# A change to a kernel

A Trainium2 kernel in raw Bass. Each change is traced through the code before it is run; then its result is given, and at the end why.

## The inputs

From the reference program:

~~~python
kernel_name = 'mk_conv_attn_hybrid_d4_conv_nchw512_r4_17d616'
~~~

The reference program's inputs, by name, type and shape:

~~~text
x: float32 [8, 128, 16, 16]
L0_conv_Wb: float32 [16, 128]
L0_conv_Wc: float32 [16, 128]
L0_conv_Wd: float32 [128, 128]
L0_conv_gamma: float32 [1]
L1_conv_W_qkv: float32 [384, 128]
L1_conv_b_qkv: float32 [384]
L1_conv_W_proj: float32 [128, 128]
L1_conv_b_proj: float32 [128]
L2_ffn_Wg: float32 [128, 8]
L2_ffn_W1: float32 [8, 128, 512]
L2_ffn_b1: float32 [8, 512]
L2_ffn_W2: float32 [8, 512, 128]
L2_ffn_b2: float32 [8, 128]
L3_attn_rope_cos: float32 [512, 16]
L3_attn_rope_sin: float32 [512, 16]
L3_attn_W_q: float32 [128, 128]
L3_attn_W_k: float32 [128, 128]
L3_attn_W_v: float32 [128, 128]
L3_attn_W_o: float32 [128, 128]
L3_attn_q_norm_w: float32 [16]
L3_attn_k_norm_w: float32 [16]
L3_ffn_router: float32 [128, 8]
L3_ffn_shared_gate: float32 [128, 64]
L3_ffn_shared_up: float32 [128, 64]
L3_ffn_shared_down: float32 [64, 128]
L3_ffn_W_gate: float32 [8, 128, 64]
L3_ffn_W_up: float32 [8, 128, 64]
L3_ffn_W_down: float32 [8, 64, 128]
~~~

## The kernel

This version passes the check below. Parts that the changes do not touch are left out, as marked.

~~~python
from contextlib import ExitStack
import concourse.bass as bass
from concourse import mybir
from concourse.alu_op_type import AluOpType as ALU
F32 = mybir.dt.float32
BF16 = mybir.dt.bfloat16
I32 = mybir.dt.int32
U32 = mybir.dt.uint32
ACT = mybir.ActivationFunctionType
AX = mybir.AxisListType
P = 128
IMAGES = 8
N = 256
TOKENS = IMAGES * N
GROUPS = 4
W = TOKENS // GROUPS
TILES = W // P
PAIR = W // N
NT = N // P
HEADS, HD = 8, 16
SLOTS = 4
EXPERTS = 8
FF = 512
FT = EXPERTS * FF // P
EH = 64
WIN = 32
KEYS = WIN + P
NO_KEY = -1.0e30
class Signal:
    def __init__(self, sem, per, ahead):
        self.sem, self.per, self.ahead = sem, per, per if ahead else 0
    def after(self, turn, count=None):
        return turn * self.per + self.ahead + (self.per if count is None else count)
    def before(self, turn):
        return turn * self.per + self.ahead
class Chain:
    def __init__(self, eng, sem, idle=None):
        self.eng, self.sem, self.idle, self.count, self.base = eng, sem, idle, 0, 0
    def turn(self, i, steps):
        self.base, self.count = i * steps, 0
    def __call__(self, ins):
        ins.then_inc(self.sem, 1)
        self.count += 1
        self.eng.wait_ge(self.sem, self.base + self.count)
        if self.idle is not None:
            self.eng.sem_inc(self.idle, 1)
    def ended(self, steps):
        assert self.count == steps, f"a turn has {self.count} linked steps, not {steps}"
def kernel_body(nc, A, out):
    with ExitStack() as ctx:
        def sb(name, shape, dt=F32):
            return ctx.enter_context(nc.sbuf_tensor(name, shape, dt))
        def sem(name):
            return ctx.enter_context(nc.semaphore(name))
        def signal(name, per, ahead=False):
            return Signal(sem(name), per, ahead)
        bank = [ctx.enter_context(nc.psum_tensor(f"bank{k}", [P, 512], F32)) for k in range(8)]
        R = sb("R", [P, TOKENS])
        XN_C = sb("XN_C", [P, TOKENS])
        XN_T = sb("XN_T", [P, TOKENS])
        R_C = sb("R_C", [P, TOKENS])
# ... lines 62 to 130 left out
        X = A["x"].rearrange("b c h w -> c b (h w)")
        OUT = out.rearrange("b c h w -> c b (h w)")
        def hold(eng):
            eng.sem_inc(idle, 1)
        def rsqrt(on, link, a, n, fused=True):
            y, v, t = rstd[:, a:a + n], var[:, a:a + n], ntmp[:, a:a + n]
            link(on.tensor_scalar(y.bitcast(I32), v.bitcast(I32), -0.5, float(0x5F3759DF), ALU.mult, ALU.add))
            for _ in range(3):
                link(on.tensor_tensor(t, y, y, ALU.mult))
                if fused:
                    link(on.scalar_tensor_tensor(t, t, -0.5, v, ALU.mult, ALU.mult))
                    link(on.scalar_tensor_tensor(y, t, 1.5, y, ALU.add, ALU.mult))
                else:
                    link(on.tensor_tensor(t, t, v, ALU.mult))
                    link(on.tensor_scalar(t, t, -0.5, 1.5, ALU.mult, ALU.add))
                    link(on.tensor_tensor(y, t, y, ALU.mult))
        RSQRT, RSQRT_POOL = 10, 13
# ... lines 148 to 162 left out
        NORM = 3 + RSQRT
# ... lines 164 to 167 left out
        with nc.Block() as block:
# ... lines 169 to 233 left out
            def _(pe):
                pe.wait_ge(s_ident, 1)
                pe.wait_ge(w_raw, 9 * 16)
                pe.wait_ge(s_zero, 2)
                for n in range(5):
                    nc.tensor.transpose(bank[n][:, 0:P], wraw[:, n, :], ident[:, :]).then_inc(s_wT, 1)
                nc.tensor.transpose(bank[6][:, 0:P], wraw[:, 6, :], ident[:, :]).then_inc(s_wT, 1)
                pe.wait_ge(s_wp, 1)
                nc.tensor.transpose(bank[6][:, P:2 * P], bias_rows[:, :], ident[:, :]).then_inc(s_wT, 1)
                for half in range(2):
                    nc.tensor.transpose(bank[5][:, half * P:(half + 1) * P], Wp_raw[:, half, :], ident[:, :]).then_inc(s_wT, 1)
            @block.vector
            def _(dve):
# ... lines 247 to 270 left out
                H = HD // 2
# ... lines 272 to 285 left out
        with nc.Block() as block:
            @block.sync
            def _(sp):
                with sp.Fori(0, GROUPS) as i:
                    sp.wait_ge(ps_d.sem, ps_d.before(i))
                    sp.dma_start(xs[:, :].rearrange("p (b n) -> p b n", n=N), X[:, bass.ds(i * PAIR, PAIR), :]).then_inc(x_in.sem, 16)
# ... lines 292 to 345 left out
                    act.wait_ge(ps_q.sem, ps_q.after(i, 2))
                    nc.scalar.copy(k_s[:, :], bank[2][0:16, :]).then_inc(a_st.sem, 1)
                    act.wait_ge(ps_d.sem, ps_d.after(i))
                    nc.scalar.copy(v_s[:, :, :].rearrange("p t c -> p (t c)"), bank[3][:, :]).then_inc(a_st.sem, 1)
                    for b in range(PAIR):
                        act.wait_ge(s_nm.sem, s_nm.after(i, b + 1))
                        for t in range(NT):
                            nc.scalar.activation(E_s[:, b, t, 0:N], bank[4 + b][:, t * N:(t + 1) * N], ACT.Exp,
                                                 bias=negmax[:, b, 0, t:t + 1],
                                                 accum_out=rowsum[:, b, 0, t:t + 1]).then_inc(s_E.sem, 1)
            @block.vector
            def _(dve):
                link = Chain(dve, s_link)
                STEPS = 9 + RSQRT
                dve.sem_inc(s_done.sem, s_done.ahead)
                with dve.Fori(0, GROUPS) as i:
                    link.turn(i, STEPS)
                    for b in range(PAIR):
                        dve.wait_ge(s_S.sem, s_S.after(i, b + 1))
                        nc.vector.tensor_reduce(negmax[:, b, 0, :], bank[4 + b][:, :].rearrange("p (t k) -> p t k", t=NT),
                                                AX.X, ALU.max, negate=True).then_inc(s_nm.sem, 1)
                    for b in range(PAIR):
                        dve.wait_ge(s_ET.sem, s_ET.after(i, b + 1))
                        nc.vector.tensor_copy(ET_s[:, b, :, :].rearrange("p k n -> p (k n)"), bank[6 + b][:, :]).then_inc(s_ETs.sem, 1)
                    dve.wait_ge(s_E.sem, s_E.after(i))
                    link(nc.vector.reciprocal(rinv[:, :, 0, :], rowsum[:, :, 0, :]))
                    link(nc.vector.tensor_scalar(rinv[:, :, 0, :], rinv[:, :, 0, :], gamma_all[:, :], None, ALU.mult))
                    for b in range(PAIR):
                        dve.wait_ge(s_O.sem, s_O.after(i, b + 1))
                        for t in range(NT):
                            a = (b * NT + t) * P
                            ins = nc.vector.scalar_tensor_tensor(r_s[:, a:a + P], bank[b][:, t * P:(t + 1) * P],
                                                                 rinv[:, b, 0, t:t + 1], xT_s[:, a:a + P], ALU.mult, ALU.add)
                    ins.then_inc(s_r.sem, 1)
                    dve.wait_ge(s_r.sem, s_r.after(i))
                    link(nc.vector.tensor_tensor(R[:, bass.ds(i * W, W)].rearrange("p (t c) -> p t c", c=P),
                                                 r_s[:, :].rearrange("p (t c) -> p t c", c=P),
                                                 bp_all[:, None, :].broadcast_to([P, TILES, P]), ALU.add))
                    dve.wait_ge(s_rc.sem, s_rc.after(i))
                    for b in range(PAIR):
                        ins = nc.vector.bn_stats(stats[:, b, :], bank[2][:, b * N:(b + 1) * N])
                    link(ins)
                    hold(dve)
                    for b in range(PAIR):
                        ins = nc.vector.bn_aggr(mm_s[:, b, :], stats[:, b, :])
                    link(ins)
                    link(nc.vector.tensor_tensor(ntmp[:, 0:PAIR], mm_s[:, :, 0], mm_s[:, :, 0], ALU.mult))
                    nc.vector.tensor_tensor(mm_s[:, :, 1], mm_s[:, :, 1], ntmp[:, 0:PAIR], ALU.add).then_inc(s_mm.sem, 1)
                    dve.wait_ge(s_gm.sem, s_gm.after(i))
                    link(nc.vector.tensor_copy(gm[:, :, :].rearrange("p b m -> p (b m)"), bank[3][:, 0:2 * PAIR]))
                    link(nc.vector.tensor_tensor(ntmp[:, 0:PAIR], gm[:, :, 0], gm[:, :, 0], ALU.mult))
                    link(nc.vector.scalar_tensor_tensor(var[:, 0:PAIR], gm[:, :, 1], 1e-5, ntmp[:, 0:PAIR],
                                                        ALU.add, ALU.subtract))
                    rsqrt(nc.vector, link, 0, PAIR)
                    for b in range(PAIR):
                        ins = nc.vector.tensor_scalar(XN_C[:, bass.ds(i * W + b * N, N)], bank[2][:, b * N:(b + 1) * N],
                                                      gm[:, b, 0:1], rstd[:, b:b + 1], ALU.subtract, ALU.mult)
                    ins.then_inc(s_done.sem, 1)
                    link.ended(STEPS)
        PARTS = 3
        BLOCKS_Q = (0, 0, 0, 1, 1, 1, 2, 2)
        BLOCKS_K = (0, 1, 2, 0, 1, 2, 0, 1)
        STACK_DMAS = len(BLOCKS_Q) + 3
        qk_dram = nc.dram_tensor("qk_parts", (IMAGES, 2, PARTS, P, N), BF16, kind="Internal").ap()
        vall = ctx.enter_context(nc.sbuf_tensor("vall", [P, TOKENS], F32))
        v_pad = ctx.enter_context(nc.sbuf_tensor("v_pad", [P, PAIR, NT, HEADS, 32], F32))
        stack = ctx.enter_context(nc.sbuf_tensor("stack", [P, PAIR, 2, HEADS, N], BF16))
        prep1 = ctx.enter_context(ExitStack())
        xs2 = prep1.enter_context(nc.sbuf_tensor("xs2", [P, 2, W], F32))
        qk_f = prep1.enter_context(nc.sbuf_tensor("qk_f", [P, 2, 2, W], F32))
        parts = prep1.enter_context(nc.sbuf_tensor("parts", [P, 2, PARTS, 2, W], BF16))
        def write_parts(sp, parts, g, b, part, done):
            for kind in range(2):
                sp.dma_start(qk_dram[bass.ds(g * PAIR, PAIR), kind, part, :, :].rearrange("b p n -> p b n"),
                             parts[:, b, part, kind, :].rearrange("p (b n) -> p b n", n=N)).then_inc(done.sem, 16)
        def read_stack(sp, image, b, done):
            rows = [qk_dram[image, kind, :, :, :].rearrange("o a (d h) n -> (o a d) (h n)", h=HEADS) for kind in range(2)]
            for n, part in enumerate(BLOCKS_Q):
                sp.dma_start(stack[n * HD:(n + 1) * HD, b, 0, :, :].rearrange("p h n -> p (h n)"),
                             rows[0][part * HD:(part + 1) * HD, :]).then_inc(done.sem, 16)
            for n, count in ((0, 3), (3, 3), (6, 2)):
                sp.dma_start(stack[n * HD:(n + count) * HD, b, 1, :, :].rearrange("p h n -> p (h n)"),
                             rows[1][0:count * HD, :]).then_inc(done.sem, 16)
        xs_in = [signal(f"l1_xs_in{b}", 16) for b in range(2)]
        p_q, p_v, a_qk, v_st = signal("l1_qk", 2 * 2), signal("l1_v", 2, True), signal("l1_qk_stored", 2, True), signal("l1_v_stored", 2, True)
        s_c1, s_r1, s_c2, s_c3 = (signal("l1_part1", 2), signal("l1_rest1", 2), signal("l1_part2", 2),
                                  signal("l1_part3", 2, True))
        s_out = [signal(f"l1_parts_in_dram{b}", 6 * 16, True) for b in range(2)]
        s_vpad = sem("v_pads_set")
        qk_in = [signal(f"l1_stack_in{b}", STACK_DMAS * 16) for b in range(PAIR)]
        with nc.Block() as block:
            @block.sync
            def _(sp):
                for b in range(2):
                    sp.sem_inc(s_out[b].sem, s_out[b].ahead)
                for i in range(GROUPS // 2):
                    for b in range(2):
                        sp.wait_ge(p_v.sem, p_v.after(i, b - 1))
                        sp.dma_start(xs2[:, b, :], XN_C[:, bass.ds((i * 2 + b) * W, W)]).then_inc(xs_in[b].sem, 16)
                    if i == 1:
                        sp.wait_ge(s_out[0].sem, s_out[0].after(0))
                        read_stack(sp, bass.ds(0, 1), 0, qk_in[0])
                    for b in range(2):
                        sp.wait_ge(s_c1.sem, s_c1.after(i, b + 1))
                        write_parts(sp, parts, i * 2 + b, b, 0, s_out[b])
                        sp.wait_ge(s_c2.sem, s_c2.after(i, b + 1))
                        write_parts(sp, parts, i * 2 + b, b, 1, s_out[b])
                        sp.wait_ge(s_c3.sem, s_c3.after(i, b + 1))
                        write_parts(sp, parts, i * 2 + b, b, 2, s_out[b])
                for b in range(2):
                    sp.wait_ge(s_out[b].sem, s_out[b].after(GROUPS // 2 - 1))
            @block.tensor
            def _(pe):
                pe.sem_inc(p_v.sem, p_v.ahead)
                with pe.Fori(0, GROUPS // 2) as i:
                    for b in range(2):
                        pe.wait_ge(xs_in[b].sem, xs_in[b].after(i))
                        pe.wait_ge(a_qk.sem, a_qk.after(i, b - 1))
                        for kind in range(2):
                            nc.tensor.matmul(bank[3 * b + kind][:, :], Wqk1[:, kind, :], xs2[:, b, :],
                                             start=True, stop=True).then_inc(p_q.sem, 1)
                        pe.wait_ge(v_st.sem, v_st.after(i, b - 1))
                        for t in range(TILES):
                            ins = nc.tensor.matmul(bank[3 * b + 2][:, t * P:(t + 1) * P], xs2[:, b, t * P:(t + 1) * P],
                                                   WvT[:, :], start=True, stop=True)
                        ins.then_inc(p_v.sem, 1)
            @block.scalar
            def _(act):
                act.sem_inc(a_qk.sem, a_qk.ahead)
                with act.Fori(0, GROUPS // 2) as i:
                    for b in range(2):
                        act.wait_ge(s_c3.sem, s_c3.after(i, b - 1))
                        for kind in range(2):
                            act.wait_ge(p_q.sem, p_q.after(i, 2 * b + kind + 1))
                            ins = nc.scalar.activation(qk_f[:, b, kind, :], bank[3 * b + kind][:, :], ACT.Identity,
                                                       bias=bqk[:, kind:kind + 1], scale=HD ** -0.5 if kind == 0 else 1.0)
                        ins.then_inc(a_qk.sem, 1)
                        act.wait_ge(s_out[b].sem, s_out[b].before(i))
                        act.wait_ge(a_qk.sem, a_qk.after(i, b + 1))
                        nc.scalar.copy(parts[:, b, 0, :, :], qk_f[:, b, :, :]).then_inc(s_c1.sem, 1)
                    for b in range(2):
                        act.wait_ge(s_r1.sem, s_r1.after(i, b + 1))
                        nc.scalar.copy(parts[:, b, 1, :, :], qk_f[:, b, :, :]).then_inc(s_c2.sem, 1)
            @block.vector
            def _(dve):
                dve.sem_inc(s_c3.sem, s_c3.ahead)
                dve.sem_inc(v_st.sem, v_st.ahead)
                with dve.Fori(0, GROUPS // 2) as i:
                    for b in range(2):
                        dve.wait_ge(p_v.sem, p_v.after(i, b + 1))
                        nc.vector.tensor_tensor(vall[:, bass.ds((i * 2 + b) * W, W)].rearrange("p (t c) -> p t c", c=P),
                                                bank[3 * b + 2][:, :].rearrange("p (t c) -> p t c", c=P),
                                                bv_all[:, None, :].broadcast_to([P, TILES, P]), ALU.add).then_inc(v_st.sem, 1)
                        dve.wait_ge(s_c1.sem, s_c1.after(i, b + 1))
                        nc.vector.tensor_tensor(qk_f[:, b, :, :], qk_f[:, b, :, :], parts[:, b, 0, :, :], ALU.subtract).then_inc(s_r1.sem, 1)
                    for b in range(2):
                        dve.wait_ge(s_c2.sem, s_c2.after(i, b + 1))
                        nc.vector.tensor_tensor(parts[:, b, 2, :, :], qk_f[:, b, :, :], parts[:, b, 1, :, :], ALU.subtract).then_inc(s_c3.sem, 1)
            @block.gpsimd
            def _(pool):
                nc.gpsimd.memset(v_pad[:, :, :, :, :], 0.0).then_inc(s_vpad, 1)
                pool.wait_ge(s_vpad, 1)
        prep1.close()
        UNITS = PAIR * HEADS
        ET_LAG, PV_LAG = 2, 3
        ON_ACT = 4
        def exists(i, n):
            return n >= 0 or not (isinstance(i, int) and i == 0)
        STORE, SPREAD, SCALE, PROJECT, ADD, NORMALISE, TURN, KEEP = 3, 6, 7, 0, 1, 5, 5, 6
        def all_turns(eng, steps):
            for s in range(UNITS):
                steps(0, s, True)
            with eng.Fori(1, GROUPS) as i:
                for s in range(UNITS):
                    steps(i, s, True)
            for s in range(HEADS + KEEP + 1):
                steps(GROUPS, s, False)
        def attention(name, windowed, Wp, qk_in):
            s_v = signal(name + "_v_padded", PAIR)
            s_S, s_nm, s_E = signal(name + "_scores", UNITS, True), signal(name + "_negmax", UNITS), signal(name + "_exp", UNITS)
            s_ET, s_PV = signal(name + "_ET", UNITS), signal(name + "_PV", UNITS, True)
            s_ETs, s_ETa = signal(name + "_ET_stored", UNITS - UNITS // ON_ACT), signal(name + "_ET_stored_act", UNITS // ON_ACT)
            s_o, s_rx, s_rT, s_oT, s_y = (signal(name + "_o", PAIR), signal(name + "_rinv_spread", PAIR), signal(name + "_rinvT", PAIR),
                                          signal(name + "_oT", PAIR), signal(name + "_y", PAIR))
            s_ri, s_mv, s_rs = signal(name + "_rinv", PAIR), signal(name + "_moments", PAIR), signal(name + "_rstd", PAIR)
            s_xn, s_xT, s_kept, s_done = (signal(name + "_xn", PAIR), signal(name + "_xnT", PAIR), signal(name + "_xn_kept", PAIR, True),
                                          signal(name + "_done", PAIR))
            s_link, s_link_p = sem(name + "_steps"), sem(name + "_pool_steps")
            def stored(u):
                return (s_ETa, u // ON_ACT + 1) if u % ON_ACT == ON_ACT - 1 else (s_ETs, u + 1 - (u + 1) // ON_ACT)
            width = 2 * (KEYS if windowed else N)
            turned = 3 * P if windowed else 2 * N
            Ew = E_s[:, :, :, :].rearrange("p j t n -> p j (t n)")[:, :, 0:P + KEYS]
            with nc.Block() as block:
                @block.sync
                def _(sp):
                    read_stack(sp, bass.ds(1, 1), 1, qk_in[1])
                    with sp.Fori(1, GROUPS) as i:
                        for b in range(PAIR):
                            sp.wait_ge(s_S.sem, s_S.after(i, (b - 1) * HEADS))
                            read_stack(sp, bass.ds(i * PAIR + b, 1), b, qk_in[b])
                @block.tensor
                def _(pe):
                    pe.sem_inc(s_S.sem, s_S.ahead)
                    pe.sem_inc(s_PV.sem, s_PV.ahead)
                    def scores(i, u):
                        b, h, j = u // HEADS % PAIR, u % HEADS, u % SLOTS
                        if h == 0:
                            pe.wait_ge(qk_in[b].sem, qk_in[b].after(i))
                        if exists(i, u - SLOTS):
                            pe.wait_ge(s_E.sem, s_E.after(i, u - SLOTS + 1))
                        q, k = stack[:, b, 0, h, :], stack[:, b, 1, h, :]
                        if windowed:
                            nc.tensor.matmul(bank[j][:, 0:2 * KEYS], identb[:, :], bandb[:, :, :].rearrange("p t s -> p (t s)"),
                                             start=True, stop=False, skip_group_check=True)
                            nc.tensor.matmul(bank[j][:, WIN:KEYS], q[:, 0:P], k[:, 0:P],
                                             start=False, stop=False, skip_group_check=True)
                            nc.tensor.matmul(bank[j][:, KEYS:2 * KEYS], q[:, P:N], k[:, P - WIN:N],
                                             start=False, stop=True, skip_group_check=True).then_inc(s_S.sem, 1)
                        else:
                            for t in range(NT):
                                ins = nc.tensor.matmul(bank[j][:, t * N:(t + 1) * N], q[:, t * P:(t + 1) * P], k,
                                                       start=True, stop=True)
                            ins.then_inc(s_S.sem, 1)
                    def turn_exp(i, u):
                        pe.wait_ge(s_E.sem, s_E.after(i, u + 1))
                        if exists(i, u - 2):
                            of, count = stored(u - 2)
                            pe.wait_ge(of.sem, of.after(i, count))
                        if windowed:
                            for n, a in enumerate((0, P + WIN, WIN)):
                                ins = nc.tensor.transpose(bank[4 + u % 2][:, n * P:(n + 1) * P],
                                                          Ew[:, u % SLOTS, a:a + P], ident[:, :])
                        else:
                            for t in range(NT):
                                for kt in range(NT):
                                    ins = nc.tensor.transpose(bank[4 + u % 2][:, kt * N + t * P:kt * N + (t + 1) * P],
                                                              E_s[:, u % SLOTS, t, kt * P:(kt + 1) * P], ident[:, :])
                        ins.then_inc(s_ET.sem, 1)
                    def values(i, u):
                        image, b, h = u // HEADS, u // HEADS % PAIR, u % HEADS
                        of, count = stored(u)
                        pe.wait_ge(of.sem, of.after(i, count))
                        if h == 0:
                            pe.wait_ge(s_v.sem, s_v.after(i, image + 1))
                            if exists(i, image - 1):
                                pe.wait_ge(s_o.sem, s_o.after(i, image))
                        rows, at = slice(32 * (h % SLOTS), 32 * (h % SLOTS) + 32), h // SLOTS * N
                        if windowed:
                            for t in range(NT):
                                nc.tensor.matmul(bank[6][rows, at + t * P:at + (t + 1) * P], v_pad[:, b, t, h, :],
                                                 ET_s[:, u % SLOTS, 0, t * P:(t + 1) * P], start=True, stop=(t == 0),
                                                 skip_group_check=True)
                            nc.tensor.matmul(bank[6][rows, at + P:at + N], v_pad[P - WIN:P, b, 0, h, :],
                                             ET_s[P - WIN:P, u % SLOTS, 1, 0:P], start=False, stop=True,
                                             skip_group_check=True).then_inc(s_PV.sem, 1)
                        else:
                            for kt in range(NT):
                                ins = nc.tensor.matmul(bank[6][rows, at:at + N], v_pad[:, b, kt, h, :],
                                                       ET_s[:, u % SLOTS, kt, :], start=(kt == 0), stop=(kt == NT - 1))
                            ins.then_inc(s_PV.sem, 1)
                    def steps(i, s, new):
                        r, image = s % HEADS, s // HEADS - 1
                        if new:
                            scores(i, s)
                        if exists(i, s - ET_LAG) and (new or s < ET_LAG):
                            turn_exp(i, s - ET_LAG)
                        if exists(i, s - PV_LAG) and (new or s < PV_LAG):
                            values(i, s - PV_LAG)
                        if r == SPREAD and exists(i, image) and (new or image < 0):
                            pe.wait_ge(s_rx.sem, s_rx.after(i, image + 1))
                            if exists(i, image - 1):
                                pe.wait_ge(s_done.sem, s_done.after(i, image))
                            for half in range(2):
                                for t in range(NT):
                                    ins = nc.tensor.transpose(bank[7][:, half * N + t * P:half * N + (t + 1) * P],
                                                              rx[:, t, half, :], ident[:, :])
                            ins.then_inc(s_rT.sem, 1)
                        if r == PROJECT and exists(i, image - 1):
                            pe.wait_ge(s_oT.sem, s_oT.after(i, image))
                            for t in range(NT):
                                for half in range(2):
                                    ins = nc.tensor.matmul(bank[7][:, t * P:(t + 1) * P], oT[:, half, t * P:(t + 1) * P],
                                                           Wp[:, half, :], start=(half == 0), stop=(half == 1))
                            ins.then_inc(s_y.sem, 1)
                        if r == TURN and exists(i, image - 1):
                            pe.wait_ge(s_xn.sem, s_xn.after(i, image))
                            for t in range(NT):
                                a = (image - 1) % PAIR * N + t * P
                                ins = nc.tensor.transpose(bank[7][:, N + t * P:N + (t + 1) * P], xn_s[:, a:a + P], ident[:, :])
                            ins.then_inc(s_xT.sem, 1)
                    all_turns(pe, steps)
                @block.scalar
                def _(act):
                    def steps(i, s, new):
                        r, image = s % HEADS, s // HEADS - 1
                        if r == NORMALISE and exists(i, image - 1):
                            b = (image - 1) % PAIR
                            act.wait_ge(s_rs.sem, s_rs.after(i, image))
                            for t in range(b * NT, (b + 1) * NT):
                                ins = nc.scalar.activation(xn_s[:, t * P:(t + 1) * P], r_s[:, t * P:(t + 1) * P], ACT.Identity,
                                                           bias=shift[:, t:t + 1], scale=rstd[:, t:t + 1])
                            ins.then_inc(s_xn.sem, 1)
                        if r == KEEP and exists(i, image - 1):
                            act.wait_ge(s_xT.sem, s_xT.after(i, image))
                            hold(act)
                            nc.scalar.copy(XN_C[:, bass.ds(i * W + (image - 1) * N, N)], bank[7][:, N:2 * N]).then_inc(s_done.sem, 1)
                        if r == STORE and exists(i, image) and (new or image < 0):
                            if exists(i, image - 1):
                                act.wait_ge(s_oT.sem, s_oT.after(i, image))
                            act.wait_ge(s_PV.sem, s_PV.after(i, (image + 1) * HEADS))
                            nc.scalar.copy(o_raw[:, :, :].rearrange("p f n -> p (f n)"), bank[6][:, :]).then_inc(s_o.sem, 1)
                        if new:
                            act.wait_ge(s_nm.sem, s_nm.after(i, s + 1))
                            if exists(i, s - SLOTS):
                                act.wait_ge(s_ET.sem, s_ET.after(i, s - SLOTS + 1))
                            for t in range(NT):
                                if windowed:
                                    to, of = (Ew[:, s % SLOTS, 0:P], bank[s % SLOTS][:, WIN:KEYS]) if t == 0 else (
                                        Ew[:, s % SLOTS, P:P + KEYS], bank[s % SLOTS][:, KEYS:2 * KEYS])
                                else:
                                    to, of = E_s[:, s % SLOTS, t, :], bank[s % SLOTS][:, t * N:(t + 1) * N]
                                ins = nc.scalar.activation(to, of,
                                                           ACT.Exp, bias=negmax[:, s // HEADS, s % HEADS, t:t + 1],
                                                           accum_out=rowsum[:, s // HEADS, s % HEADS, t:t + 1])
                            ins.then_inc(s_E.sem, 1)
                        u = s - ET_LAG
                        if exists(i, u) and (new or u < 0) and u % ON_ACT == ON_ACT - 1:
                            act.wait_ge(s_ET.sem, s_ET.after(i, u + 1))
                            if exists(i, u - SLOTS):
                                act.wait_ge(s_PV.sem, s_PV.after(i, u - SLOTS + 1))
                            nc.scalar.copy(ET_s[:, u % SLOTS, :, :].rearrange("p k n -> p (k n)")[:, 0:turned],
                                           bank[4 + u % 2][:, 0:turned]).then_inc(s_ETa.sem, 1)
                    all_turns(act, steps)
                @block.vector
                def _(dve):
                    link = Chain(dve, s_link)
                    STEPS = 3
                    def steps(i, s, new):
                        r, image = s % HEADS, s // HEADS - 1
                        if new:
                            dve.wait_ge(s_S.sem, s_S.after(i, s + 1))
                            nc.vector.tensor_reduce(negmax[:, s // HEADS, s % HEADS, :],
                                                    bank[s % SLOTS][:, 0:width].rearrange("p (t k) -> p t k", t=NT),
                                                    AX.X, ALU.max, negate=True).then_inc(s_nm.sem, 1)
                        u = s - ET_LAG
                        if exists(i, u) and (new or u < 0) and u % ON_ACT != ON_ACT - 1:
                            dve.wait_ge(s_ET.sem, s_ET.after(i, u + 1))
                            if exists(i, u - SLOTS):
                                dve.wait_ge(s_PV.sem, s_PV.after(i, u - SLOTS + 1))
                            nc.vector.tensor_copy(ET_s[:, u % SLOTS, :, :].rearrange("p k n -> p (k n)")[:, 0:turned],
                                                  bank[4 + u % 2][:, 0:turned]).then_inc(s_ETs.sem, 1)
                        if r == STORE and exists(i, image) and (new or image < 0):
                            if exists(i, image - 1):
                                dve.wait_ge(s_rx.sem, s_rx.after(i, image))
                            dve.wait_ge(s_E.sem, s_E.after(i, (image + 1) * HEADS))
                            nc.vector.reciprocal(rinv[:, image % PAIR, :, :], rowsum[:, image % PAIR, :, :]).then_inc(s_ri.sem, 1)
                        if r == SCALE and exists(i, image) and (new or image < 0):
                            dve.wait_ge(s_rT.sem, s_rT.after(i, image + 1))
                            dve.wait_ge(s_o.sem, s_o.after(i, image + 1))
                            nc.vector.tensor_tensor(oT[:, :, :].rearrange("p f n -> p (f n)"), o_raw[:, :, :].rearrange("p f n -> p (f n)"),
                                                    bank[7][:, :], ALU.mult).then_inc(s_oT.sem, 1)
                        if r == ADD and exists(i, image - 1):
                            image -= 1
                            b = image % PAIR
                            link.turn(i * PAIR + image, STEPS)
                            dve.wait_ge(s_kept.sem, s_kept.after(i, image - 1))
                            dve.wait_ge(s_y.sem, s_y.after(i, image + 1))
                            link(nc.vector.tensor_tensor(r_s[:, b * N:(b + 1) * N], bank[7][:, 0:N],
                                                         R[:, bass.ds(i * W + image * N, N)], ALU.add))
                            for t in range(b * NT, (b + 1) * NT):
                                ins = nc.vector.bn_stats(stats[:, t, :], r_s[:, t * P:(t + 1) * P])
                            link(ins)
                            hold(dve)
                            for t in range(b * NT, (b + 1) * NT):
                                ins = nc.vector.bn_aggr(mv[:, t, :], stats[:, t, :])
                            link(ins)
                            dve.sem_inc(s_mv.sem, 1)
                            link.ended(STEPS)
                    all_turns(dve, steps)
                @block.gpsimd
                def _(pool):
                    link = Chain(pool, s_link_p, idle)
                    def pad(i, b):
                        pool.wait_ge(s_PV.sem, s_PV.after(i, (b - 1) * HEADS))
                        hold(pool)
                        nc.gpsimd.tensor_copy(v_pad[:, b, :, :, 0:HD],
                                              vall[:, bass.ds(i * W + b * N, N)].rearrange("p (t h d) -> p t h d", t=NT, d=HD)).then_inc(s_v.sem, 1)
                    def spread(i, image):
                        if exists(i, image - 1):
                            pool.wait_ge(s_rT.sem, s_rT.after(i, image))
                        pool.wait_ge(s_ri.sem, s_ri.after(i, image + 1))
                        hold(pool)
                        nc.gpsimd.tensor_copy(rx[:, :, :, :].rearrange("p t f (j r) -> p t (f j) r", r=32),
                                              rinv[:, image % PAIR, :, :].rearrange("p h t -> p t h")[:, :, :, None].broadcast_to([P, NT, HEADS, 32])
                                              ).then_inc(s_rx.sem, 1)
                    def rsqrt_image(i, image):
                        a = image % PAIR * NT
                        link.turn(i * PAIR + image, RSQRT_POOL + 2)
                        pool.wait_ge(s_mv.sem, s_mv.after(i, image + 1))
                        hold(pool)
                        link(nc.gpsimd.tensor_scalar(var[:, a:a + NT], mv[:, a:a + NT, 1], 1e-5, None, ALU.add))
                        rsqrt(nc.gpsimd, link, a, NT, fused=False)
                        link(nc.gpsimd.tensor_tensor(shift[:, a:a + NT], mv[:, a:a + NT, 0], rstd[:, a:a + NT], ALU.mult))
                        nc.gpsimd.tensor_scalar(shift[:, a:a + NT], shift[:, a:a + NT], -1.0, None, ALU.mult).then_inc(s_rs.sem, 1)
                        link.ended(RSQRT_POOL + 2)
                    def keep(i, image):
                        b = image % PAIR
                        pool.wait_ge(s_xn.sem, s_xn.after(i, image + 1))
                        hold(pool)
                        if not windowed:
                            nc.gpsimd.tensor_copy(XN_T[:, bass.ds(i * W + image * N, N)], xn_s[:, b * N:(b + 1) * N])
                        nc.gpsimd.tensor_copy(R[:, bass.ds(i * W + image * N, N)], r_s[:, b * N:(b + 1) * N]).then_inc(s_kept.sem, 1)
                    pool.sem_inc(s_kept.sem, s_kept.ahead)
                    def turn(i):
                        pad(i, 0)
                        if exists(i, -2):
                            rsqrt_image(i, -2)
                        if exists(i, -1):
                            spread(i, -1)
                        if exists(i, -2):
                            keep(i, -2)
                        pad(i, 1)
                        if exists(i, -1):
                            rsqrt_image(i, -1)
                        spread(i, 0)
                        if exists(i, -1):
                            keep(i, -1)
                    turn(0)
                    with pool.Fori(1, GROUPS) as i:
                        turn(i)
                    rsqrt_image(GROUPS, -2)
                    spread(GROUPS, -1)
                    keep(GROUPS, -2)
                    rsqrt_image(GROUPS, -1)
                    keep(GROUPS, -1)
        attention("l1", False, Wp1, qk_in)
        layer2 = ctx.enter_context(ExitStack())
        def sb2(name, shape, dt=F32):
            return layer2.enter_context(nc.sbuf_tensor(name, shape, dt))
        PB = sb2("PB", [P, GROUPS * 2 * W])
        z_s = sb2("z_s", [P, 3, 2 * W])
        g_s = sb2("g_s", [P, 3, 2 * W])
        h_s = sb2("h_s", [P, 3, W])
        xs_in = signal("l2_xs_in", 16)
        s_S, s_nm, s_E = signal("l2_scores", 2, True), signal("l2_negmax", 2), signal("l2_exp", 2)
        s_ET, s_ETs, s_O = signal("l2_ET", 2), signal("l2_ET_stored", 2), signal("l2_O", 2)
        s_xn, s_xT, s_xTs, s_xc = signal("l2_xn", 1), signal("l2_xnT", 1), signal("l2_xnT_stored", 1), signal("l2_xn_c", 1, True)
        s_lg, s_gap, s_e, s_p = signal("l2_logits", 1), signal("l2_gap", 1), signal("l2_gate_exp", 1), signal("l2_gates", 1)
        s_pb, s_done = signal("l2_gate_rows", 2), signal("l2_done", 2, True)
        s_link = sem("l2_steps")
        with nc.Block() as block:
            @block.sync
            def _(sp):
                with sp.Fori(0, GROUPS) as i:
                    sp.wait_ge(s_S.sem, s_S.before(i))
                    sp.dma_start(xs[:, :], XN_C[:, bass.ds(i * W, W)]).then_inc(xs_in.sem, 16)
            @block.tensor
            def _(pe):
                pe.sem_inc(s_S.sem, s_S.ahead)
                with pe.Fori(0, GROUPS) as i:
                    pe.wait_ge(xs_in.sem, xs_in.after(i))
                    pe.wait_ge(s_done.sem, s_done.before(i))
                    for b in range(PAIR):
                        for t in range(NT):
                            a = b * N + t * P
                            ins = nc.tensor.matmul(bank[b][:, t * N:(t + 1) * N], xs[:, a:a + P], xs[:, b * N:(b + 1) * N],
                                                   start=True, stop=True)
                        ins.then_inc(s_S.sem, 1)
                    for b in range(PAIR):
                        pe.wait_ge(s_E.sem, s_E.after(i, b + 1))
                        for t in range(NT):
                            for kt in range(NT):
                                ins = nc.tensor.transpose(bank[2 + b][:, kt * N + t * P:kt * N + (t + 1) * P],
                                                          E_s[:, b, t, kt * P:(kt + 1) * P], ident[:, :])
                        ins.then_inc(s_ET.sem, 1)
                    for b in range(PAIR):
                        pe.wait_ge(s_ETs.sem, s_ETs.after(i, b + 1))
                        for t in range(NT):
                            for kt in range(NT):
                                ins = nc.tensor.matmul(bank[4 + b][:, t * P:(t + 1) * P], ET_s[:, b, kt, t * P:(t + 1) * P],
                                                       XN_T[:, bass.ds(i * W + (b * NT + kt) * P, P)],
                                                       start=(kt == 0), stop=(kt == NT - 1))
                        ins.then_inc(s_O.sem, 1)
                    pe.wait_ge(s_xn.sem, s_xn.after(i))
                    for t in range(TILES):
                        ins = nc.tensor.transpose(bank[6][:, t * P:(t + 1) * P], xn_s[:, t * P:(t + 1) * P], ident[:, :])
                    ins.then_inc(s_xT.sem, 1)
                    pe.wait_ge(s_xTs.sem, s_xTs.after(i))
                    for t in range(TILES):
                        ins = nc.tensor.matmul(bank[7][:, t * EXPERTS:(t + 1) * EXPERTS], xc_s[:, t * P:(t + 1) * P], Wg[:, :],
                                               start=True, stop=True)
                    ins.then_inc(s_lg.sem, 1)
                    pe.wait_ge(s_p.sem, s_p.after(i))
                    for w in range(2):
                        for t in range(TILES):
                            ins = nc.tensor.transpose(bank[w][:, t * P:(t + 1) * P],
                                                      gate[:, 3 + w, t:t + 1].broadcast_to([P, P]), ident[:, :])
                        ins.then_inc(s_pb.sem, 1)
            @block.scalar
            def _(act):
                act.sem_inc(s_done.sem, s_done.ahead)
                with act.Fori(0, GROUPS) as i:
                    for b in range(PAIR):
                        act.wait_ge(s_nm.sem, s_nm.after(i, b + 1))
                        for t in range(NT):
                            ins = nc.scalar.activation(E_s[:, b, t, :], bank[b][:, t * N:(t + 1) * N], ACT.Exp,
                                                       bias=negmax[:, b, 0, t:t + 1], accum_out=rowsum[:, b, 0, t:t + 1])
                        ins.then_inc(s_E.sem, 1)
                    act.wait_ge(s_xc.sem, s_xc.before(i))
                    act.wait_ge(s_xT.sem, s_xT.after(i))
                    nc.scalar.copy(xc_s[:, :], bank[6][:, :]).then_inc(s_xTs.sem, 1)
                    act.wait_ge(s_gap.sem, s_gap.after(i))
                    nc.scalar.activation(gate[:, 1, :], gate[:, 0, :], ACT.Exp).then_inc(s_e.sem, 1)
                    for w in range(2):
                        act.wait_ge(s_pb.sem, s_pb.after(i, w + 1))
                        hold(act)
                        nc.scalar.copy(PB[:, bass.ds(i * 2 * W + w * W, W)], bank[w][:, :]).then_inc(s_done.sem, 1)
            @block.vector
            def _(dve):
                link = Chain(dve, s_link)
                STEPS = 3 + NORM + 3
# ... lines 868 to 900 left out
            def _(pool):
                pool.sem_inc(s_xc.sem, s_xc.ahead)
                with pool.Fori(0, GROUPS) as i:
                    pool.wait_ge(s_xTs.sem, s_xTs.after(i))
                    hold(pool)
                    nc.gpsimd.tensor_copy(XN_C[:, bass.ds(i * W, W)], xc_s[:, :]).then_inc(s_xc.sem, 1)
# ... lines 907 to 910 left out
        D_LAG, RING = 3, 3
        with nc.Block() as block:
# ... lines 913 to 937 left out
            def _(dve):
                link = Chain(dve, s_link)
                STEPS = 2 + NORM
# ... lines 941 to 972 left out
            def _(pool):
                with pool.Fori(0, GROUPS) as i:
                    for f in range(FT):
                        pool.wait_ge(s_g.sem, s_g.after(i, f + 1))
                        if f >= RING:
                            pool.wait_ge(s_D.sem, s_D.after(i, f - RING + 1))
                        nc.gpsimd.tensor_tensor(h_s[:, f % RING, :], g_s[:, f % RING, 0:W], g_s[:, f % RING, W:2 * W],
                                                ALU.add).then_inc(s_h.sem, 1)
        layer2.close()
        prep3 = ctx.enter_context(ExitStack())
        def sb3(name, shape, dt=F32):
            return prep3.enter_context(nc.sbuf_tensor(name, shape, dt))
# ... lines 985 to 1000 left out
        with nc.Block() as block:
# ... lines 1002 to 1064 left out
            def _(dve):
                link = Chain(dve, s_link)
                STEPS = 3 + RSQRT
# ... lines 1068 to 1101 left out
            def _(pool):
                H = HD // 2
                with pool.Fori(0, GROUPS // 2) as i:
                    for b in range(2):
                        pool.wait_ge(s_rms.sem, s_rms.after(i, b + 1))
                        for t in range(TILES):
                            x = qk3[:, b, t, :].rearrange("p (c h d) -> p c h d", c=2, d=HD)
                            y = qb[:, b, t, :].rearrange("p (c h d) -> p c h d", c=2, d=HD)
                            s = sinw[:, t % NT, :, None, :].broadcast_to([P, 2, HEADS, HD])
                            nc.gpsimd.tensor_tensor(y[:, :, :, 0:H], x[:, :, :, H:HD], s[:, :, :, 0:H], ALU.mult)
                            ins = nc.gpsimd.tensor_tensor(y[:, :, :, H:HD], x[:, :, :, 0:H], s[:, :, :, H:HD], ALU.mult)
                        ins.then_inc(s_rot.sem, 1)
        prep3.close()
        attention("l3", True, Wo3, qk_in3)
        ALL = TOKENS // P
# ... lines 1117 to 1142 left out
            def _(act):
                act.wait_ge(s_sh, 1)
                nc.scalar.activation(pr[:, 1, :, :], pr[:, 0, :, :], ACT.Exp).then_inc(s_pe, 1)
                for g in range(GROUPS):
                    act.wait_ge(s_rT, (g + 1) * TILES)
                    nc.scalar.copy(R_C[:, g * W:(g + 1) * W], bank[g][:, :]).then_inc(s_rc, 1)
                for g in range(GROUPS):
                    act.wait_ge(s_wT, (g + 1) * TILES)
                    nc.scalar.copy(wT[:, g * W:(g + 1) * W], bank[g][0:PARTS * EXPERTS, :])
# ... lines 1152 to 1181 left out
        BLOCKS = 5
# ... lines 1183 to 1213 left out
            def _(act):
                with act.Fori(0, GROUPS) as i:
                    for n in range(BLOCKS):
                        m = P if n < 4 else EH
                        act.wait_ge(s_G.sem, s_G.after(i, n + 1))
                        if n >= 2:
                            act.wait_ge(s_m.sem, s_m.after(i, n - 1))
                        nc.scalar.activation(a_s[0:m, n % 2, :], bank[n % 2][0:m, :], ACT.Silu).then_inc(s_si.sem, 1)
# ... lines 1222 to 1244 left out
            def _(sp):
                sp.sem_inc(s_out.sem, s_out.ahead)
                with sp.Fori(0, GROUPS) as i:
                    sp.wait_ge(s_sum.sem, s_sum.after(i))
                    sp.dma_start(OUT[:, bass.ds(i * PAIR, PAIR), :], y_s[:, :].rearrange("p (b n) -> p b n", n=N)).then_inc(s_out.sem, 16)
                sp.wait_ge(s_out.sem, 16 * (GROUPS + 1))
_INS = ["x", "L0_conv_Wb", "L0_conv_Wc", "L0_conv_Wd", "L0_conv_gamma", "L1_conv_W_qkv", "L1_conv_b_qkv",
# ... lines 1252 to 1255 left out
def kernel(**inputs):
# ... lines 1257 to 1262 left out
    for name in _INS:
        a = _np.ascontiguousarray(inputs[name])
        arrays[f"in_{name}_dram"] = a
        args[name] = nc.dram_tensor(f"in_{name}_dram", a.shape, _mybir.dt.from_np(a.dtype), kind="ExternalInput").ap()
    out = nc.dram_tensor("out_0_dram", (8, 128, 16, 16), _mybir.dt.float32, kind="ExternalOutput").ap()
# ... lines 1268 to 1271 left out
~~~

## The check

Each version is built for the chip and then run in the instruction-level simulator with its race detector on. The run must end, and the outputs must be finite and agree with the reference within bounds. A version can fail by a data race, a semaphore race, a deadlock, NaN or inf, wrong values, a read of memory that it has not written, or a refusal by the build. The simulator fills memory that was never written with NaN and refuses most reads of bytes that still belong to an earlier tile.

## Change 1, to the kernel above

~~~diff
--- before.py
+++ after.py
@@ -508,10 +508,10 @@
         prep1.close()
         UNITS = PAIR * HEADS
         ET_LAG, PV_LAG = 2, 3
-        ON_ACT = 4
+        ON_ACT = 1024
         def exists(i, n):
             return n >= 0 or not (isinstance(i, int) and i == 0)
-        STORE, SPREAD, SCALE, PROJECT, ADD, NORMALISE, TURN, KEEP = 3, 6, 7, 0, 1, 5, 5, 6
+        INVERT, STORE, SPREAD, SCALE, PROJECT, ADD, NORMALISE, TURN, KEEP = 2, 3, 6, 7, 0, 1, 5, 5, 6
         def all_turns(eng, steps):
             for s in range(UNITS):
                 steps(0, s, True)
@@ -695,7 +695,7 @@
                                 dve.wait_ge(s_PV.sem, s_PV.after(i, u - SLOTS + 1))
                             nc.vector.tensor_copy(ET_s[:, u % SLOTS, :, :].rearrange("p k n -> p (k n)")[:, 0:turned],
                                                   bank[4 + u % 2][:, 0:turned]).then_inc(s_ETs.sem, 1)
-                        if r == STORE and exists(i, image) and (new or image < 0):
+                        if r == INVERT and exists(i, image) and (new or image < 0):
                             if exists(i, image - 1):
                                 dve.wait_ge(s_rx.sem, s_rx.after(i, image))
                             dve.wait_ge(s_E.sem, s_E.after(i, (image + 1) * HEADS))
~~~

### Trace

1. Hunks, in order.
 - `ON_ACT` goes from 4 to 1024. It feeds `stored(u)`, the periods of `s_ETs` and `s_ETa`, and the engine split of the bank 4/5 to `ET_s` copies.
 - A constant `INVERT` = 2 is added; the other phase names keep their values.
 - The DVE reciprocal of `rowsum` into `rinv`, with its `s_rx` and `s_E` waits and `s_ri` increment, moves from r == 3 to r == 2.

2. New periods. `UNITS = PAIR * HEADS` = 16. `s_ETs` has period 16 - 16//1024 = 16, and `s_ETa` has period 0. On paper every copy would be on DVE, 16 per turn. Does the split agree for every u that is executed?

3. Copy guards. Each stream uses `u = s - ET_LAG`, so u runs from -2 to 13 in a turn, never 14 or 15. ACT copies if `u % ON_ACT == ON_ACT - 1`. For u = 0..13 that is false. For u = -2, -2 % 1024 = 1022, so DVE. For u = -1, -1 % 1024 = 1023, which equals `ON_ACT - 1`, so ACT copies and increments `s_ETa`. One copy per later turn therefore stays on ACT. DVE makes 15 copies per looped turn, not 16.

4. Turn 0 in numbers. `exists(0, n)` is false for negative n. DVE copies u = 0..13 at s = 2..15, leaving `s_ETs` at 14. PE waits in `values(0, u)` use `stored(u) = (s_ETs, u + 1)`. The last, u = 12, wants 13. `turn_exp(0, 13)` wants `stored(11)`, 12. All of these are met; `s_ETa` is never waited on. Turn 0 finishes.

5. The moved reciprocal, turn 0. At s = 10 image is 0; it waits for `s_E.after(0, 8)`. ACT supplies those eight exps at s = 0..7, none of which needs DVE work beyond s = 7. At turn 1, s = 2, image is -1: the wait is `s_rx.after(1, -1)` = 1, met by `spread(0, 0)`, which needs only `s_ri` = 1 from turn 0. The `rowsum` half for b = 1 is rewritten by ACT only from s = 8, after `s_nm` increments that DVE issues later than the reciprocal. The write to `rinv` alternates halves and keeps its `s_rx` wait. This move holds in order and in data.

6. Turn 1, s = 0 on PE. `turn_exp(1, -2)` waits on `stored(-4)`: count = -3 - (-3 // 1024) = -3 + 1 = -2, so the target is 16 - 2 = 14, present. Its transpose lets DVE copy u = -2; `s_ETs` becomes 15. That copy also needs `s_PV` for u - 4, already issued in turn 0. `values(1, -3)` waits on `stored(-3)`: count -2 + 1 = -1, target 15, met.

7. Turn 1, s = 1 on PE. `scores(1, 1)` is issued, then `turn_exp(1, -1)` waits for 15 again and transposes into bank 5. Next is `values(1, -2)`: `stored(-2)` gives `(s_ETs, -1 + 1 = 0)`, so `of.after(i, count)` = 1 * 16 + 0 = 16. The counter stands at 15. Who supplies the sixteenth increment?

8. ACT takes the u = -1 copy and increments `s_ETa`, which does not help. DVE skips u = -1. Its next `s_ETs` increment is the u = 0 copy at s = 2, but at that step DVE first executes `dve.wait_ge(s_S.sem, s_S.after(i, s + 1))` for the scores of unit 2, and the copy also needs `s_ET` from `turn_exp(1, 0)`. PE issues both only after `values(1, -2)`. PE waits on DVE and DVE on PE, with no other incrementer of `s_ETs`. Does an `ahead` bias rescue it? `s_ETs` is made without `ahead`, so no.

9. Remaining places. `values(i, -1)` and `turn_exp(i, 1)` would wait on `s_ETa` for 0, which orders nothing, and could race with the ACT copy of u = -1. PE is already stuck at `values(1, -2)`, so neither is reached. Before that point bank 5 is reused only after count 15, and the unit 13 copy was count 14. With the old value 4 the same wait had target 12: turn 0 gave 11 DVE copies and u = -2 the twelfth, which agrees.

10. Weighing. The `s_ETa` race is possible but lies beyond the stall. The reciprocal move closes. The stall is certain on every schedule, in the l1 attention at the second turn: PE wants `s_ETs` >= 16 while it can only reach 15. The forecast is a deadlock.

Verdict before the run: it deadlocks (chance of passing: 2 in 100).

### Result

The version deadlocked.

~~~text
DeadlockException: Deadlock detected!
simulate(): machine quiescent with 18 timeline(s) still parked — deadlock:
  Core 0: PE waits for DVE, DVE waits for PE.
  The program has branches, so an instruction said to be still to come may never run.
  Core 0: PE is stuck at I-1026 (Matmult, kernel.py:604): l1_ET_stored (Sem150) is 15 and must be >= 16. DVE I-1629 (TensorCopy, kernel.py:696) adds 1 on each pass of its loop, and DVE is stuck in that loop at I-1671; 15 more instructions would add to it.
  Core 0: DVE is stuck at I-1671 (TensorReduce, kernel.py:688): l1_scores (Sem145) is 34 and must be >= 35. PE I-993 (Matmult, kernel.py:567) adds 1 on each pass of its loop, and PE is stuck in that loop at I-1026; 15 more instructions would add to it.
  Core 0: PL is stuck at I-1989 (EventSemaphore, just before kernel.py:739): l1_rinv (Sem157) is 1 and must be >= 2. DVE I-1681 (Reciprocal, kernel.py:702) would add 1, but comes 5 instructions after I-1671, where DVE is stuck; 2 mor
~~~

## Trying a fix

Steps 3, 7 and 8 found this fault: -1 % 1024 equals `ON_ACT - 1`, so ACT takes the copy of unit -1. `l1_ET_stored` stays at 15 against 16 for PE at line 604, while DVE at line 688 holds `l1_scores` 34 against 35. All copies, negative units included, must go to DVE.

~~~diff
--- before.py
+++ after.py
@@ -509,5 +509,4 @@
         UNITS = PAIR * HEADS
         ET_LAG, PV_LAG = 2, 3
-        ON_ACT = 1024
         def exists(i, n):
             return n >= 0 or not (isinstance(i, int) and i == 0)
@@ -525,5 +524,5 @@
             s_S, s_nm, s_E = signal(name + "_scores", UNITS, True), signal(name + "_negmax", UNITS), signal(name + "_exp", UNITS)
             s_ET, s_PV = signal(name + "_ET", UNITS), signal(name + "_PV", UNITS, True)
-            s_ETs, s_ETa = signal(name + "_ET_stored", UNITS - UNITS // ON_ACT), signal(name + "_ET_stored_act", UNITS // ON_ACT)
+            s_ETs = signal(name + "_ET_stored", UNITS)
             s_o, s_rx, s_rT, s_oT, s_y = (signal(name + "_o", PAIR), signal(name + "_rinv_spread", PAIR), signal(name + "_rinvT", PAIR),
                                           signal(name + "_oT", PAIR), signal(name + "_y", PAIR))
@@ -533,5 +532,5 @@
             s_link, s_link_p = sem(name + "_steps"), sem(name + "_pool_steps")
             def stored(u):
-                return (s_ETa, u // ON_ACT + 1) if u % ON_ACT == ON_ACT - 1 else (s_ETs, u + 1 - (u + 1) // ON_ACT)
+                return s_ETs, u + 1
             width = 2 * (KEYS if windowed else N)
             turned = 3 * P if windowed else 2 * N
@@ -670,11 +669,4 @@
                                                            accum_out=rowsum[:, s // HEADS, s % HEADS, t:t + 1])
                             ins.then_inc(s_E.sem, 1)
-                        u = s - ET_LAG
-                        if exists(i, u) and (new or u < 0) and u % ON_ACT == ON_ACT - 1:
-                            act.wait_ge(s_ET.sem, s_ET.after(i, u + 1))
-                            if exists(i, u - SLOTS):
-                                act.wait_ge(s_PV.sem, s_PV.after(i, u - SLOTS + 1))
-                            nc.scalar.copy(ET_s[:, u % SLOTS, :, :].rearrange("p k n -> p (k n)")[:, 0:turned],
-                                           bank[4 + u % 2][:, 0:turned]).then_inc(s_ETa.sem, 1)
                     all_turns(act, steps)
                 @block.vector
@@ -690,5 +682,5 @@
                                                     AX.X, ALU.max, negate=True).then_inc(s_nm.sem, 1)
                         u = s - ET_LAG
-                        if exists(i, u) and (new or u < 0) and u % ON_ACT != ON_ACT - 1:
+                        if exists(i, u) and (new or u < 0):
                             dve.wait_ge(s_ET.sem, s_ET.after(i, u + 1))
                             if exists(i, u - SLOTS):
~~~

Each turn now has sixteen DVE copies, and `stored(u)` waits for `u + 1`. At turn 1, `values(1, -3)` wants 14, which turn 0 supplies, and `values(1, -2)` wants 15, supplied by the copy of unit -2. Banks 4 and 5 and the `ET_s` slots keep their waits, in l3 as well. The remaining risk is an ordering that the ACT copy supplied or a fault in the earlier reciprocal; recounting its `s_rx`, `s_E` and `s_ri` waits shows none. Chance of passing: 92 in 100.

The patched version passed the check.

The run confirms in the simulator, not on a chip, that the patch cures the fault; the move to `INVERT` passed with it. It gives up only the split and its constant; all copies, that of unit -1 included, are now on DVE. The forecast's "Each turn now has sixteen DVE copies" is false of turn 0, which makes 14, and of the closing turn after the loop, which makes 2. "must go to DVE" is too strong: a split whose owners and counts agree would also do. No other printed place needs mending.

## Why change 1 failed

Rule, from the code: the wrapped counting in `stored` is sure to hold if `ON_ACT` divides `UNITS` = 16, and 1024 does not. Besides giving unit -1 to ACT, it floors `u + 1 - (u + 1) // ON_ACT` to one too many for a unit of -2 or below: `values(1, -2)` asks for sixteen increments where the copy of that unit is number 15.

`ON_ACT = 4` protected these lines before the change: the period is 12, the same target is 12, and turn 0 gives 11 copies with u = -2 the twelfth. A chip would hang too, since the increment never comes; the Trainium skill's "Debugging Trainium Hangs" lists unsatisfiable semaphore waits as a cause.

The trace in hindsight. The forecast of the trace was right; steps 7 and 8 decided it and hold. Step 6 computed the floor term but did not say that it makes every target on `s_ETs` for a unit of -2 or below one too high. The try's cause names the owner of unit -1 and not this term, but its patch of `stored` removes both.

The claim of step 5, that the move holds, is borne out in the simulator: the patched version keeps `INVERT` at 2. The second fault of step 9, a wait on `s_ETa` for 0, was not run. The patched version cannot have it, since it has no `s_ETa`: `stored(-1)` in turn 1 asks `s_ETs` for 16, and the u = -1 copy on DVE is number 16.

To carry over. When a constant that splits work between two semaphores changes in a software-pipelined loop, check that it divides the units per turn if wrapped, negative unit numbers pick the owner and the count, and evaluate owner and target for the negative units at the first loop turn against the increments actually made.
